# A change to a kernel

A Trainium2 kernel in raw Bass. Each change is traced through the code before it is run; then its result is given, and at the end why.

## The inputs

From the reference program:

~~~python
kernel_name = 'mk_conv_attn_hybrid_d4_conv_nchw512_r4_017889'
~~~

The reference program's inputs, by name, type and shape:

~~~text
x: float32 [8, 128, 16, 16]
L0_conv_Wq: float32 [16, 128]
L0_conv_bq: float32 [16]
L0_conv_Wk: float32 [16, 128]
L0_conv_bk: float32 [16]
L0_conv_Wv: float32 [128, 128]
L0_conv_bv: float32 [128]
L0_conv_gamma: float32 [1]
L0_conv_Wf: float32 [128, 128]
L0_conv_bn_w: float32 [128]
L0_conv_bn_b: float32 [128]
L0_conv_bn_mean: float32 [128]
L0_conv_bn_var: float32 [128]
L1_conv_Wq: float32 [64, 128]
L1_conv_bq: float32 [64]
L1_conv_Wk: float32 [64, 128]
L1_conv_bk: float32 [64]
L1_conv_Wv: float32 [128, 128]
L1_conv_bv: float32 [128]
L1_conv_Ws: float32 [16, 128]
L1_conv_bs: float32 [16]
L1_conv_We: float32 [16, 128]
L1_conv_be: float32 [16]
L2_attn_Wq: float32 [128, 128]
L2_attn_bq: float32 [128]
L2_attn_Wk: float32 [128, 128]
L2_attn_bk: float32 [128]
L2_attn_Wv: float32 [128, 128]
L2_attn_bv: float32 [128]
L2_attn_Wo: float32 [128, 128]
L2_attn_bo: float32 [128]
L2_ffn_gate_w: float32 [128, 8]
L2_ffn_gate_b: float32 [8]
L2_ffn_w1: float32 [8, 128, 512]
L2_ffn_b1: float32 [8, 512]
L2_ffn_w2: float32 [8, 512, 128]
L2_ffn_b2: float32 [8, 128]
L3_attn_Wq: float32 [128, 128]
L3_attn_Wkv: float32 [128, 256]
L3_attn_Wo: float32 [128, 128]
L3_attn_bo: float32 [128]
L3_ffn_router_w: float32 [128, 8]
L3_ffn_w1: float32 [8, 128, 256]
L3_ffn_w2: float32 [8, 256, 128]
L3_ffn_w3: float32 [8, 128, 256]
~~~

## The kernel

This version passes the check below. Parts that the changes do not touch are left out, as marked.

~~~python
from contextlib import ExitStack
import numpy as np
import concourse.bass as bass
from concourse import mybir
F32 = mybir.dt.float32
F32R = mybir.dt.float32r
BF16 = mybir.dt.bfloat16
ALU = mybir.AluOpType
ACT = mybir.ActivationFunctionType
AX = mybir.AxisListType
P = 128
B = 8
N = 256
S = N // P
T = B * N
# ... lines 16 to 18 left out
E = 8
# ... lines 20 to 22 left out
CH = 512
NCH = T // CH
BLK = B * P
# ... lines 26 to 30 left out
LN_EPS = 1e-5
# ... lines 32 to 46 left out
class Chain:
    def __init__(self, engine, sem):
        self.engine, self.sem, self.base, self.n, self.total = engine, sem, None, 0, 0
    def done(self, ins):
        ins.then_inc(self.sem, 1)
        self.n += 1
        return ins
    def wait(self):
        if self.base is None:
            self.engine.wait_ge(self.sem, self.total + self.n)
        else:
            self.engine.wait_ge(self.sem, self.base + self.n)
# ... lines 59 to 65 left out
def build(nc, a, out):
    ctx = ExitStack()
    with ctx:
        def sb(name, shape, dt=F32):
            return ctx.enter_context(nc.sbuf_tensor(name, shape, dt))
        def sem(name):
            return ctx.enter_context(nc.semaphore(name))
        ps = ctx.enter_context(nc.psum_tensor("ps", [P, 8, CH], F32))
# ... lines 74 to 76 left out
        def wc(name, lo=0, hi=None, rows=P):
            x, y = AT[name]
            return w[0:rows, x + lo:(y if hi is None else x + hi)]
        ident = wc("ident")
        identb = sb("identb", [P, P], BF16)
        t = sb("t", [P, S, B, P])
        halfs = sb("halfs", [P, B])
# ... lines 84 to 87 left out
        mv = sb("mv", [P, S, B, 2])
        var = sb("var", [P, S, B])
        rstd = sb("rstd", [P, S, B])
# ... lines 91 to 101 left out
        s_w, s_w2, s_id = sem("packed_loaded"), sem("rest_loaded"), sem("identb_ready")
        s_set_pe, s_set_v, s_set_p = sem("setup_pe"), sem("setup_dve"), sem("setup_pool")
        s_rot = sem("rotated_ready")
        dve_s, pool_s = sem("dve_steps"), sem("pool_steps")
# ... lines 106 to 130 left out
        m = {n: sem("l01_" + n) for n in names}
        block = room.enter_context(nc.Block())
        chv, chp = Chain(None, dve_s), Chain(None, pool_s)
        def ln_moments(dve, ch, halves, images=range(B)):
            for s in halves:
                for b in images:
                    k = dve.bn_stats(stats[:, s, b, :], t[:, s, b, :])
            ch.done(k)
            ch.wait()
            for s in halves:
                for b in images:
                    k = dve.bn_aggr(mv[:, s, b, :], stats[:, s, b, :])
            ch.done(k)
# ... lines 144 to 169 left out
        def _(pool):
# ... lines 171 to 179 left out
            pool.tensor_tensor(bn_s[:], wc("bn_w"), bn_inv[:], ALU.mult).then_inc(s_set_p, 1)
# ... lines 181 to 197 left out
            pool.sem_inc(s_rot, 1)
        @block.tensor
        def _(pe):
            pe.wait_ge(s_w, 16)
            pe.matmul(ps[:, 0, 0:P], wc("Wv0"), wc("Wf0"), start=True, stop=True)
            pe.matmul(ps[:, 0, P:P + 1], wc("Wf0"), wc("bv0"), start=True, stop=True).then_inc(s_set_pe, 1)
            pe.wait_ge(s_set_v, 2)
            def keep_busy(bank, n):
                for _ in range(n):
                    pe.matmul(bank, ident, w[:, 0:CH], start=True, stop=True)
            def projections(p):
                pe.wait_ge(m[f"xs{p}"], 16)
                pe.matmul(bank(p, 0)[0:3 * KD], wc("Wqk0"), xs[:, p, :], start=True, stop=True).then_inc(m["qkp"], 1)
# ... lines 211 to 251 left out
            def keys1(p):
                pe.wait_ge(m["pr"], L + p + 1)
                pe.matmul(bank(p, 0)[0:KD], wc("We1"), x1[:, p, :], start=True, stop=True).then_inc(m["kep"], 1)
# ... lines 255 to 272 left out
            def tokens(p):
# ... lines 274 to 276 left out
                x.then_inc(m["tp"], 1)
            in_step((projections, energies, transposes, fused, projections1(0), projections1(1), keys1))
            staggered(((energies1, 0), (transposes1, 2), (attended1, 3), (tokens, 4)))
            pe.wait_ge(s_rot, 1)
# ... lines 281 to 283 left out
        def _(act):
            act.wait_ge(s_set_v, 3)
            act.preload_act_table(ACT.Exp)
            def queries_keys(p):
                act.wait_ge(m["qkp"], p + 1)
                act.activation(q0[:, p, :], bank(p, 0)[0:KD], ACT.Identity, bias=wc("bq0", rows=KD)).then_inc(m["qk0"], 1)
                act.activation(k0[:, p, :], bank(p, 0)[2 * KD:3 * KD], ACT.Identity, bias=wc("bk0", rows=3 * KD)[2 * KD:]).then_inc(m["qk0"], 1)
# ... lines 291 to 295 left out
            def copy(p):
                act.wait_ge(m["atp"], 2 * p + 1)
                act.activation(AT0[:, p, 0:2, :], bank(p, 0).rearrange("p (a b) -> p a b", a=2), ACT.Copy).then_inc(m["at0a"], 1)
# ... lines 299 to 301 left out
            def keys1(p):
                act.wait_ge(m["kep"], p + 1)
                act.activation(ke1[:, p, :], bank(p, 0)[0:KD], ACT.Identity, bias=wc("be1", rows=KD)).then_inc(m["ke"], 1)
            def gate_exp(p):
                act.wait_ge(m["z"], p + 1)
                act.activation(g1[:, p, :], g1[:, p, :], ACT.Exp, scale=-1.0 / QK1).then_inc(m["ez"], 1)
# ... lines 308 to 312 left out
            def tokens(p):
                act.wait_ge(m["tp"], p + 1)
                act.activation(t[:, :, 2 * p:2 * p + 2, :].rearrange("p s b c -> p b s c"),
                               bank(p, 1).rearrange("p (b s c) -> p b s c", b=2, s=2), ACT.Copy).then_inc(m["tdone"], 1)
# ... lines 317 to 320 left out
        def _(dve):
            chv.engine = dve
            dve.wait_ge(s_w, 16)
            dve.tensor_copy(identb[:], ident).then_inc(s_id, 1)
            dve.wait_ge(s_set_pe, 1)
            dve.tensor_scalar(gM[:], ps[:, 0, 0:P], wc("gamma"), None, ALU.mult).then_inc(s_set_v, 1)
            dve.tensor_scalar(bn_t[:], ps[:, 0, P:P + 1], wc("gamma"), wc("bn_mean"), ALU.mult, ALU.subtract).then_inc(s_set_v, 1)
            dve.wait_ge(s_set_p, 1)
            dve.wait_ge(s_set_v, 2)
            dve.tensor_scalar(bn_t[:], bn_t[:], bn_s[:], wc("bn_b"), ALU.mult, ALU.add).then_inc(s_set_v, 1)
# ... lines 331 to 345 left out
            def projected1(half):
                def step(p):
                    dve.wait_ge(m["prp"], L * half + p + 1)
                    dve.tensor_tensor(pr1[:, p, 2 * half:2 * half + 2], banks(p)[:, :, 0:272],
                                      wc("bias1")[:, None].to_broadcast([P, 2, 272]), ALU.add).then_inc(m["pr"], 1)
                return step
            def gate_sums(p):
# ... lines 353 to 355 left out
                dve.tensor_reduce(g1[:, p, :], qk1[:, p], AX.X, ALU.add).then_inc(m["z"], 1)
# ... lines 357 to 375 left out
            def attended1(p):
                dve.wait_ge(m["vp"], p + 1)
                dve.tensor_tensor(x2[:, p, :], x1[:, p, :], bank(p, 0), ALU.add).then_inc(m["x2"], 1)
# ... lines 379 to 384 left out
        xc = sb("xc", [P, S, B, P])
        lnT = sb("lnT", [P, S, BLK])
        xH = sb("xH", [P, T], F32R)
        xL = sb("xL", [P, T], F32R)
        acc = sb("acc", [P, T])
# ... lines 390 to 396 left out
        ln = {n: sem("ln_" + n) for n in "var rst nrm".split()}
        def ln_variance(dve, ch, s):
            ch.wait()
            dve.tensor_scalar(var[:, s, :], mv[:, s, :, 1], LN_EPS, None, ALU.add).then_inc(ln["var"], 1)
        def ln_pool(pool, n, s):
            pool.wait_ge(ln["var"], S * n + s + 1)
            pool.tensor_tensor(rstd[:, s, :], var[:, s, :], halfs[:], ALU.pow).then_inc(ln["rst"], 1)
        def ln_apply(dve, n, s):
            dve.wait_ge(ln["rst"], S * n + s + 1)
            for b in range(B):
                k = dve.tensor_scalar(xc[:, s, b, :], t[:, s, b, :], mv[:, s, b, 0:1], rstd[:, s, b:b + 1], ALU.subtract, ALU.mult)
            k.then_inc(ln["nrm"], 1)
        def add_bias(pool, n, name, done):
            for s in range(S):
                pool.wait_ge(ln["nrm"], S * n + s + 1)
                ts = t[:, s]
                pool.tensor_tensor(ts, ts, wc(name)[:, None].to_broadcast([P, B, P]), ALU.add).then_inc(done, 1)
        def keep_busy(pe, bank, n):
            for _ in range(n):
                pe.matmul(ps[:, bank, :], ident, w[:, 0:CH], start=True, stop=True)
        def flat(banks):
            return banks.rearrange("p a b -> p (a b)")
        def ln_transposes(pe, n, done, s, bank=0, each=B):
            pe.wait_ge(ln["nrm"], S * n + s + 1)
            for b in range(B):
                x = pe.transpose(ps[:, bank + 2 * s + b // 4, (b % 4) * P:(b % 4 + 1) * P], xc[:, s, b, :], ident)
                if b % each == each - 1:
                    x.then_inc(done, 1)
        m2 = {n: sem("at2_" + n) for n in "ltp lt qp kp vp q kc vc ep e pn pp red wp wd pred ot op done".split()}
# ... lines 426 to 441 left out
        def _(pool):
            for s in range(S):
                ln_pool(pool, 0, s)
# ... lines 445 to 463 left out
            ln_pool(pool, 1, 0)
        @block2.scalar
        def _(act):
            act.preload_act_table(ACT.Exp)
            def normalised(s, g):
                act.wait_ge(m2["ltp"], 2 * s + g + 1)
                act.activation(lnT[:, s, g * CH:(g + 1) * CH], ps[:, LB2 + 2 * s + g, :], ACT.Copy).then_inc(m2["lt"], 1)
            def keys(s):
                for g in range(2):
                    act.wait_ge(m2["kp"], 2 * s + g + 1)
                    act.activation(qkv[:, s, 4 * g:4 * g + 4, P:2 * P], ps[:, KB2 + g, :].rearrange("p (i n) -> p i n", i=4), ACT.Copy).then_inc(m2["kc"], 1)
            def values(s):
                act.wait_ge(m2["vp"], s + 1)
                act.activation(qkv[:, s, :, 2 * P:3 * P], eight(VB2[s]), ACT.Copy).then_inc(m2["vc"], 1)
            def exponentials(s):
                act.wait_ge(m2["ep"], s + 1)
                act.activation(sc2[:, s], sc2[:, s], ACT.Exp).then_inc(m2["e"], 1)
            def sums(s):
                act.wait_ge(m2["pred"], B * (s + 1))
                act.activation(oT2[:, s, :], flat(ps[:, OTB2:OTB2 + 2, :]), ACT.Identity, bias=wc("bv2")).then_inc(m2["ot"], 1)
# ... lines 484 to 496 left out
        def _(pe):
            def column(s, i):
                return lnT[:, s, i * P:(i + 1) * P]
# ... lines 500 to 509 left out
            def values(s):
                for i in range(B):
                    x = pe.matmul(ps[:, VB2[s] + i // 4, (i % 4) * P:(i % 4 + 1) * P], column(s, i), wc("Wqkv2", 2 * P, 3 * P), start=True, stop=True)
                x.then_inc(m2["vp"], 1)
            def final_bias(s):
                for g in range(2):
                    pe.matmul(ps[:, FB2[s] + g, :].rearrange("p (i n) -> p i n", i=4), ones[:],
                              wc("bo2", rows=1)[:, None].to_broadcast([1, 4, P]), start=True, stop=False)
            def final(s):
                pe.wait_ge(m2["ot"], s + 1)
                for g in range(2):
                    for b in range(4):
                        x = pe.matmul(ps[:, FB2[s] + g, b * P:(b + 1) * P], oT2[:, s, (4 * g + b) * P:(4 * g + b + 1) * P], wc("Wo2"),
                                      start=False, stop=b == 3)
                x.then_inc(m2["op"], 1)
            def sums(s):
                if s:
                    pe.wait_ge(m2["ot"], s)
                for q in range(B):
                    weighted_there(pe, s, q)
                    o = ps[:, OTB2 + q // 4, (q % 4) * P:(q % 4 + 1) * P]
                    for k in range(B):
                        x = pe.matmul(o, pw[:, q, k, :], ident, start=k == 0, stop=k == B - 1)
                    x.then_inc(m2["pred"], 1)
            keep_busy(pe, OTB2, 2)
            ln_transposes(pe, 0, m2["ltp"], 0, LB2, 4)
            pe.wait_ge(m2["lt"], 2)
            queries(0)
            keys(0)
            ln_transposes(pe, 0, m2["ltp"], 1, LB2, 4)
            values(0)
            pe.wait_ge(m2["lt"], 4)
# ... lines 542 to 556 left out
            keep_busy(pe, OTB2, 3)
# ... lines 558 to 560 left out
        def _(dve):
            chv.engine = dve
            def projected(s):
                dve.wait_ge(m2["qp"], s + 1)
                dve.tensor_tensor(qkv[:, s, :, 0:P], eight(QB2), bb2[:, :, 0:P], ALU.add).then_inc(m2["q"], 1)
            def products(s):
# ... lines 567 to 569 left out
                for q in range(B):
# ... lines 571 to 574 left out
                    else:
                        if own_before is not None:
# ... lines 577 to 588 left out
            def over_width(s, q, src):
                return dve.tensor_reduce(sc2[:, s, q], src.rearrange("p k (h d) -> p k h d", h=H), AX.X, ALU.add)
            def centre(s):
# ... lines 592 to 595 left out
                dve.tensor_tensor(sc, sc, mx2[:, s][:, :, None].to_broadcast([P, B, B, H]), ALU.subtract).then_inc(m2["ep"], 1)
            def normalise(s):
                dve.wait_ge(m2["e"], s + 1)
                chv.done(dve.tensor_reduce(mx2[:, s], sc2[:, s].rearrange("p q k h -> p q h k"), AX.X, ALU.add))
# ... lines 600 to 604 left out
            def add(s):
                dve.wait_ge(m2["op"], s + 1)
                ts = t[:, s]
                dve.tensor_tensor(ts, ts, ps[:, FB2[s]:FB2[s] + 2, :].rearrange("p a (b c) -> p (a b) c", c=P), ALU.add).then_inc(m2["done"], 1)
            for s in range(S):
                ln_variance(dve, chv, s)
            for s in range(S):
                ln_apply(dve, 0, s)
# ... lines 613 to 622 left out
            add(0)
            dve.wait_ge(m2["done"], 1)
            ln_moments(dve, chv, [0])
            ln_variance(dve, chv, 0)
            ln_apply(dve, 1, 0)
            add(1)
# ... lines 629 to 660 stand in the diff
        def summed(c):
            return (E - 2) * NCH + LAST_ORDER.index((1, c)) + 1 + FREE_ACC
        def gate_feature_major(xT, s):
            return xT[:].rearrange("p (b s n) -> p b s n", b=B, s=S)[:, :, s, :]
        def experts(layer, w_in, n_up, hid, gate_w, gate_b):
            hc = hid // P
# ... lines 667 to 670 left out
            lg = own(f"lg_{layer}", [P, R, E])
            pg = own(f"pg_{layer}", [P, R, E])
            gmx = own(f"gmx_{layer}", [P, R])
            cmp = own(f"cmp_{layer}", [P, R, E, E])
# ... lines 675 to 680 left out
            hraw = own(f"hraw_{layer}", [P, 2, hc, CH])
            hH = own(f"hH_{layer}", [P, 2, hc, CH], F32R)
            hL = own(f"hL_{layer}", [P, 2, hc, CH], F32R)
            yg = own(f"yg_{layer}", [P, 2, CH])
            def rounds(engine):
                for k in range(2 * NCH):
                    yield 0, k, False
                with engine.Fori(1, E // 2 - 1) as j:
                    for k in range(2 * NCH):
                        yield j, k, False
                for k in range(2 * NCH):
                    yield E // 2 - 1, k, True
            z = {n: sem(f"ex{layer}_" + n) for n in "split wH hp act hm hH hl yp yg acc".split()}
            zw = [[sem(f"ex{layer}_{n}{p}") for n in ("w", "ga", "gb")] for p in range(2)]
            fin = {n: sem(f"fin{layer}_" + n) for n in "tp done st".split()}
            nn = 1 + layer
            blk = room.enter_context(nc.Block())
            @blk.sync
            def _(sp):
                def weights(j, p):
                    sp.wait_ge(z["split"], 2 * j + p + 1)
                    sp.dma_start(wraw[:, p, :], w_in[bass.ds(2 * j + p, 1)].rearrange("e p n -> p (e n)")).then_inc(zw[p][0], 16)
                def gates(j, p):
                    e = 2 * j + p
                    sp.wait_ge(z["yg"], NCH * e + 1)
# ... lines 706 to 710 left out
                sp.wait_ge(gs["gT"], layer + 1)
                for s in range(S):
                    sp.dma_start(gd[layer].rearrange("e (b s n) -> s b e n", b=B, s=S)[s], gT[s * B * E:(s + 1) * B * E, :]).then_inc(gs["st"], 16)
                sp.wait_ge(gs["st"], 16 * S * (layer + 1))
                gates(0, 0)
                gates(0, 1)
                with sp.Fori(1, E // 2) as j:
# ... lines 718 to 720 left out
                if layer == 1:
                    for c in range(NCH):
                        sp.wait_ge(z["acc"], summed(c))
                        sp.dma_start(out.rearrange("b c n -> c b n")[:, 2 * c:2 * c + 2, :],
                                     acc[:, c * CH:(c + 1) * CH].rearrange("c (b n) -> c b n", b=2)).then_inc(fin["st"], 16)
                    sp.wait_ge(fin["st"], 16 * NCH)
            @blk.gpsimd
            def _(pool):
                pool.sem_inc(z["split"], FREE_W)
                chp.engine = pool
# ... lines 731 to 739 stand in the diff
                lower(0, 0)
                if layer == 0:
                    for i, (name, wh, wl) in enumerate((("Wq3", wq3H, wq3L), ("Wk3", wk3H, wk3L), ("Wv3", wv3H, wv3L))):
                        pool.wait_ge(w3["h"], i + 1)
                        pool.tensor_tensor(wl[:], wc(name), wh[:].bitcast(F32), ALU.subtract).then_inc(w3["l"], 1)
                    pool.wait_ge(w3["h"], 4)
                    pool.tensor_tensor(wtmp[:], wc("Wo3"), wo3[:, 0], ALU.subtract).then_inc(w3["r"], 1)
                    pool.wait_ge(w3["r"], 1)
                    pool.wait_ge(w3["h"], 5)
                    pool.tensor_tensor(wo3[:, 2], wtmp[:], wo3[:, 1], ALU.subtract).then_inc(w3["o"], 1)
                    chp.done(pool.tensor_copy(bo3p[:, 0], wc("bo3", rows=3)))
                    chp.wait()
                    chp.done(pool.tensor_tensor(bo3r[:], wc("bo3", rows=3), bo3p[:, 0], ALU.subtract))
# ... lines 753 to 755 left out
                    chp.done(pool.tensor_tensor(bo3p[:, 2], bo3r[:], bo3p[:, 1], ALU.subtract))
                    chp.wait()
                    for i in range(3):
                        chp.done(pool.tensor_scalar(bo3p[:, i], bo3p[:, i], wc("ident", i, i + 1, rows=3), None, ALU.mult))
                    chp.wait()
                    chp.done(pool.tensor_tensor(bo3s[:], bo3p[:, 0], bo3p[:, 1], ALU.add))
                    chp.wait()
                    chp.done(pool.tensor_tensor(bo3s[:], bo3s[:], bo3p[:, 2], ALU.add))
                    chp.wait()
                with pool.Fori(0, E // 2 - 1) as j:
                    lower(j, 1)
                    lower(j + 1, 0)
                lower(E // 2 - 1, 1)
                if layer == 0:
                    pair_pool(pool, 0)
# ... lines 771 to 787 stand in the diff
                    act.wait_ge(w3["r"], 1)
                    act.activation(wo3[:, 1], wtmp[:], ACT.Copy).then_inc(w3["h"], 1)
                act.preload_act_table(ACT.Gelu if layer == 0 else ACT.Silu)
                for j, k, last in rounds(act):
                    item = 2 * NCH * j + k
                    act.wait_ge(z["hl"], 2 * (item - 1) + FREE_H)
                    def high(g):
# ... lines 795 to 797 left out
                        act.activation(hH[:, k % 2, 2 * g:2 * g + 2, :], hraw[:, k % 2, 2 * g:2 * g + 2, :], ACT.Copy).then_inc(z["hH"], 1)
# ... lines 799 to 807 left out
                    if layer == 1:
                        act.wait_ge(z["yp"], item - 1 + FREE_Y)
                        for h in range(hc):
                            act.wait_ge(z["hm"], item * hc + h + 1)
                            act.activation(hH[:, k % 2, h, :], hraw[:, k % 2, h, :], ACT.Copy).then_inc(z["hH"], 1)
                    if isinstance(j, int) and item == 0:
                        act.wait_ge(gs["gp"], layer + 1)
                        act.activation(gT[:], ps[:, 7, 0:P], ACT.Copy).then_inc(gs["gT"], 1)
                if layer == 0:
                    pair_high(act, 0)
# ... lines 818 to 850 stand in the diff
                    item, (p, c) = 2 * NCH * j + k, place(k, last)
                    xa, xb = xH[:, c * CH:(c + 1) * CH], xL[:, c * CH:(c + 1) * CH]
                    if c == 0:
                        pe.wait_ge(z["split"], 2 * j + p + 1 + FREE_W)
                    for h in range(hc):
                        if not (isinstance(item, int) and item == 0):
# ... lines 857 to 864 left out
                def down(j, k, last):
                    item, p = 2 * NCH * j + k, place(k, last)[0]
# ... lines 867 to 875 left out
                def sums_transposed(c):
                    pe.wait_ge(z["acc"], summed(c))
                    for i in range(4):
                        x = pe.transpose(ps[:, 6 + c % 2, i * P:(i + 1) * P], acc[:, c * CH + i * P:c * CH + (i + 1) * P], ident)
                    x.then_inc(fin["tp"], 1)
                up(0, 0, False)
                for j, k, last in rounds(pe):
                    if not (last and k == 2 * NCH - 1):
                        up(j, k + 1, last)
                    if isinstance(j, int) and j == 0 and k == 0:
                        gates_transposed()
                    down(j, k, last)
                    if layer == 0 and last and k in (NCH, NCH + 1):
                        sums_transposed(k - NCH)
                    if layer == 0 and last and k == NCH + 2:
                        pair_transposes(pe, 0)
                if layer == 0:
                    pair_transposes(pe, 1)
            @blk.vector
            def _(dve):
                chv.engine = dve
                half = hc // 2
                def upper(j, p):
                    dve.wait_ge(zw[p][0], 16 * (j + 1))
                    if not isinstance(j, int) or j > 0:
                        dve.wait_ge(z["yp"], NCH * (2 * j + p - 1) + FREE_Y)
                        dve.wait_ge(z["yg"], NCH * (2 * j + p - 1) + FREE_Y)
                    if layer == 0:
                        dve.tensor_copy(bias[:, p, :], wraw[:, p, wcols:])
                    dve.tensor_copy(wH[:, p, 0:wcols], wraw[:, p, 0:wcols]).then_inc(z["wH"], 1)
# ... lines 906 to 920 stand in the diff
                    dve.tensor_tensor(gate_feature_major(xL, s), lnv, gate_feature_major(xH, s).bitcast(F32), ALU.subtract).then_inc(gs["xl"], 1)
                dve.wait_ge(gs["lgp"], layer + 1)
                lgb = ps[:, 6, 0:R * E].rearrange("p (r e) -> p r e", r=R)
                if gate_b is None:
                    chv.done(dve.tensor_copy(lg[:], lgb))
                else:
                    chv.done(dve.tensor_tensor(lg[:], lgb, wc(gate_b)[:, None].to_broadcast([P, R, E]), ALU.add))
# ... lines 928 to 930 left out
                dve.tensor_tensor(lg[:], lg[:], gmx[:, :, None].to_broadcast([P, R, E]), ALU.subtract).then_inc(gs["ep"], 1)
                dve.wait_ge(gs["e"], layer + 1)
                chv.done(dve.tensor_reduce(gmx[:], pg[:], AX.X, ALU.add))
# ... lines 934 to 936 left out
                chv.done(dve.tensor_tensor(pg[:], pg[:], gmx[:, :, None].to_broadcast([P, R, E]), ALU.mult))
                chv.wait()
                for i in range(E):
# ... lines 940 to 943 left out
                    if i + 1 < E:
                        k = dve.tensor_tensor(cmp[:, :, i, i + 1:E], pg[:, :, i + 1:E], expert_i(E - 1 - i), ALU.is_gt)
                chv.done(k)
                def multiplied_up(j, k):
                    item = 2 * NCH * j + k
# ... lines 949 to 954 left out
                chv.done(dve.tensor_reduce(lg[:], cmp[:], AX.X, ALU.add))
                chv.wait()
                k = dve.scalar_tensor_tensor(lg[:], lg[:], TOPK - 0.5, pg[:], ALU.is_lt, ALU.mult)
                if layer == 0:
                    k.then_inc(gs["g"], 1)
                else:
                    chv.done(k)
                    chv.wait()
                    chv.done(dve.tensor_reduce(gmx[:], lg[:], AX.X, ALU.add))
# ... lines 964 to 966 left out
                    dve.tensor_tensor(lg[:], lg[:], gmx[:, :, None].to_broadcast([P, R, E]), ALU.mult).then_inc(gs["g"], 1)
                def add_sums(c):
                    dve.wait_ge(fin["tp"], c + 1)
                    tc = t[:, :, 2 * c:2 * c + 2, :].rearrange("p s b c -> p b s c")
                    dve.tensor_tensor(tc, tc, ps[:, 6 + c % 2, :].rearrange("p (b s c) -> p b s c", b=2, s=2), ALU.add).then_inc(fin["done"], 1)
                def moments_of_sums(c):
                    dve.wait_ge(fin["done"], c + 1)
                    ln_moments(dve, chv, range(S), (2 * c, 2 * c + 1))
                def gated(j, k, last):
                    item, (p, c) = 2 * NCH * j + k, place(k, last)
# ... lines 977 to 979 left out
                    dve.wait_ge(z["acc"], item - 1 + FREE_ACC)
                    gsl = G[:, p, c * CH:(c + 1) * CH]
                    if layer == 0:
                        dve.scalar_tensor_tensor(yg[:, k % 2, :], ps[:, 4 + k % 2, :], bias[:, p, hc:hc + 1],
                                                 gsl, ALU.add, ALU.mult).then_inc(z["yg"], 1)
                    else:
                        dve.tensor_tensor(yg[:, k % 2, :], ps[:, 4 + k % 2, :], gsl, ALU.mult).then_inc(z["yg"], 1)
                def added(j, k, last):
                    item, c = 2 * NCH * j + k, place(k, last)[1]
                    ac = acc[:, c * CH:(c + 1) * CH]
                    dve.wait_ge(z["yg"], item + 1 + FREE_Y)
                    dve.tensor_tensor(ac, ac, yg[:, k % 2, :], ALU.add).then_inc(z["acc"], 1)
                def before(step, j, k, last):
                    if k > 0:
# ... lines 994 to 1000 stand in the diff
                        multiplied_up(j, k)
                    late = layer == 0 or (isinstance(j, int) and item == 1)
                    if not late:
                        before(gated, j, k, last)
                    for g in range(2):
                        src, hi = hraw[:, k % 2, g * half:(g + 1) * half, :], hH[:, k % 2, g * half:(g + 1) * half, :]
                        dve.wait_ge(z["hH"], 2 * item + g + 1)
                        dve.tensor_tensor(hL[:, k % 2, g * half:(g + 1) * half, :], src, hi.bitcast(F32), ALU.subtract).then_inc(z["hl"], 1)
# ... lines 1009 to 1015 left out
                    if k == NCH + 1 and not last:
                        upper(j + 1, 0)
                    if layer == 0 and last and k in (NCH + 1, NCH + 2):
                        add_sums(k - NCH - 1)
                        moments_of_sums(k - NCH - 1)
                        pair_variance(dve, chv, k - NCH - 1)
                    if layer == 0 and last and k in (NCH + 2, NCH + 3):
                        pair_apply(dve, k - NCH - 2)
                if layer == 0:
                    pair_low(dve, 0)
                gated(E // 2 - 1, 2 * NCH - 1, True)
                added(E // 2 - 1, 2 * NCH - 1, True)
                if layer == 0:
                    pair_low(dve, 1)
# ... lines 1030 to 1045 left out
        m3 = {n: sem("at3_" + n) for n in
              "sm sa vp vf v0 vr v prj pru prl sp sb sub ex p tp pt op o otp ot fp done".split()}
        block4 = room.enter_context(nc.Block())
        QKB, TB, SB, OB, FB = 0, 1, 2, 6, 7
        def images(engine, step, around=None):
# ... lines 1051 to 1062 left out
        def there(b, g):
            return not isinstance(b, int) or b < B
# ... lines 1065 to 1071 left out
        def _(pool):
            pair_pool(pool, 2)
            pair_pool(pool, 3)
            def split_values(b):
# ... lines 1076 to 1081 left out
                pool.wait_ge(m3["v0"], 2 * b + 1)
                pool.tensor_tensor(r, v, vp3[:, b, :, :, 0, :], ALU.subtract).then_inc(m3["vr"], 1)
                pool.wait_ge(m3["vr"], b + 1)
                pool.tensor_copy(vp3[:, b, :, :, 1, :], r).then_inc(m3["v0"], 1)
                pool.wait_ge(m3["v0"], 2 * b + 2)
                pool.tensor_tensor(vp3[:, b, :, :, 2, :], r, vp3[:, b, :, :, 1, :], ALU.subtract).then_inc(m3["v"], 1)
            split_values(0)
# ... lines 1089 to 1094 stand in the diff
            def upper(b, g, part, bank=QKB):
                act.wait_ge(m3["prj"], 4 * b + 2 * g + part + 1)
                dst, scale = ((q3H, DH ** -0.5), (k3H, 1.0))[part]
                act.activation(dst[:, g, :], ps[:, bank, part * N:(part + 1) * N], ACT.Copy, scale=scale).then_inc(m3["pru"], 1)
            def rounded(b, g):
                i = 4 * b + g
                act.wait_ge(m3["sp"], i + 1)
                if not (isinstance(b, int) and i < 2):
                    act.wait_ge(m3["ex"], 4 * (i - 1))
                act.activation(s3[:, g % 2], ps[:, SB + 2 * (g % 2):SB + 2 * (g % 2) + 2, :].rearrange("p a (s n) -> p (a s) n", s=2), ACT.Copy).then_inc(m3["sb"], 1)
            def exponentials(b, g):
                i = 4 * b + g
                act.wait_ge(m3["sub"], 4 * i + 4)
                if not (isinstance(b, int) and i < 2):
                    act.wait_ge(m3["tp"], i - 1)
                with nc.allow_low_precision(reason="the reference's sum here is bfloat16; the accumulator itself is float32"):
                    for r in range(4):
                        act.activation(p3[:, g % 2, r, :], s3[:, g % 2, r, :], ACT.Exp, accum_out=smb3[:, g, r:r + 1]).then_inc(m3["ex"], 1)
            def evacuate(b, g):
                i = 4 * b + g
                act.wait_ge(m3["tp"], i + 1)
                if not (isinstance(b, int) and i < 2):
                    act.wait_ge(m3["op"], i - 1)
                act.activation(pT3[:, g % 2].rearrange("p h k n -> p (h k n)"), psb(TB), ACT.Copy).then_inc(m3["pt"], 1)
            for n in range(4):
                upper(*fragment(0, 0, n), bank=n)
            def values_out(c, n):
                act.wait_ge(m3["vp"], c + n)
                act.activation(v3f[:, 2 * c:2 * (c + n)].rearrange("p b s c -> p (b s c)"), flat(ps[:, 4 + c:4 + c + n, :]), ACT.Copy).then_inc(m3["vf"], 1)
# ... lines 1124 to 1127 left out
            pair_high(act, 2)
            exponentials(0, 0)
            pair_high(act, 3)
            def step(b, g, first):
# ... lines 1132 to 1135 left out
                if there(*fragment(b, g, 5)[:2]):
                    upper(*fragment(b, g, 5))
                if there(*ahead(b, g, 1)):
                    exponentials(*ahead(b, g, 1))
                if first and g == 0:
                    values_out(2, 1)
# ... lines 1142 to 1147 stand in the diff
            pe.wait_ge(w3["o"], 1)
            pe.wait_ge(c3["xl"], 2)
            def project(b, g, part, bank=QKB):
                n = 4 * b + 2 * g + part
                if not (isinstance(b, int) and n < 4):
                    pe.wait_ge(m3["prl"], n)
                xa, xb = xH[:, bass.ds(b * N, N)], xL[:, bass.ds(b * N, N)]
# ... lines 1155 to 1159 left out
            def scores(b, g):
# ... lines 1161 to 1163 left out
                if not (isinstance(b, int) and i < 2):
                    pe.wait_ge(m3["sb"], i - 1)
                for h in (2 * g, 2 * g + 1):
                    r, q = 32 * (h % 4), h // 4
                    for s in range(S):
                        o = ps[:, SB + 2 * (g % 2) + h % 2, s * N:(s + 1) * N]
# ... lines 1170 to 1172 left out
            def transposed(b, g):
                i = 4 * b + g
                pe.wait_ge(m3["p"], 4 * i + 4)
                if not (isinstance(b, int) and i == 0):
# ... lines 1177 to 1182 left out
                x.then_inc(m3["tp"], 1)
            def values(b, g):
# ... lines 1185 to 1188 left out
                if g % 2 == 0 and not (isinstance(b, int) and i == 0):
# ... lines 1190 to 1197 left out
            def out_transposed(b):
                pe.wait_ge(m3["o"], 2 * b + 2)
                if not (isinstance(b, int) and b == 0):
# ... lines 1201 to 1214 left out
            def project_values(c):
                if c >= 2:
                    pe.wait_ge(c3["xl"], c + 1)
                for i in range(4):
                    o, cols = ps[:, 4 + c, i * P:(i + 1) * P], slice(c * CH + i * P, c * CH + (i + 1) * P)
                    pe.matmul(o, xH[:, cols], wv3H[:], start=True, stop=False)
                    pe.matmul(o, xL[:, cols], wv3H[:], start=False, stop=False)
                    x = pe.matmul(o, xH[:, cols], wv3L[:], start=False, stop=True)
                x.then_inc(m3["vp"], 1)
            def sums_transposed(c):
                for i in range(4):
                    x = pe.transpose(ps[:, 6 + c % 2, i * P:(i + 1) * P], acc[:, c * CH + i * P:c * CH + (i + 1) * P], ident)
# ... lines 1227 to 1238 left out
            pair_transposes(pe, 2)
            project(*fragment(0, 0, 5))
            pair_transposes(pe, 3)
            def step(b, g, first):
# ... lines 1243 to 1250 left out
                    values(*((b, g - 1) if g else (b - 1, 3)))
                if g == 1 and not first:
                    out_transposed(b - 1)
                if g == 2 and not first:
                    final(b - 1)
                transposed(b, g)
# ... lines 1257 to 1265 stand in the diff
            def lower(b, g, part, bank=QKB):
                dve.wait_ge(m3["pru"], 4 * b + 2 * g + part + 1)
                src = ps[:, bank, part * N:(part + 1) * N]
                if part == 0:
                    x = dve.scalar_tensor_tensor(q3L[:, g, :], src, DH ** -0.5, q3H[:, g, :].bitcast(F32), ALU.mult, ALU.subtract)
                else:
                    x = dve.scalar_tensor_tensor(k3S[:, g, :], k3H[:, g, :].bitcast(F32), wc("kmask"), src, ALU.mult, ALU.add)
                x.then_inc(m3["prl"], 1)
            def centre(b, g):
                dve.wait_ge(m3["sb"], 4 * b + g + 1)
# ... lines 1276 to 1279 left out
                for r in range(4):
                    dve.tensor_scalar(s3[:, g % 2, r, :], s3[:, g % 2, r, :], mx3[:, g, r:r + 1], None, ALU.subtract).then_inc(m3["sub"], 1)
# ... lines 1282 to 1287 left out
            def evacuate(b, g):
                i = 4 * b + g
                dve.wait_ge(m3["tp"], i + 1)
                dve.wait_ge(m3["op"], i - 1)
                dve.tensor_copy(pT3[:, g % 2].rearrange("p h k n -> p (h k n)"), psb(TB)).then_inc(m3["pt"], 1)
            def gather(b, half):
                dve.wait_ge(m3["op"], 4 * b + 2 * half + 2)
                if half == 0 and (not isinstance(b, int) or b > 0):
                    dve.wait_ge(m3["otp"], b)
                with nc.allow_low_precision(reason="the reference's output here is bfloat16; the sum itself is float32"):
                    dve.tensor_reduce(by_head(o3b[:])[:, :, 4 * half:4 * half + 4, :],
                                      ps[:, OB, 0:384].rearrange("p (s h a d) -> p s h d a", s=S, h=4, a=3),
                                      AX.X, ALU.add).then_inc(m3["o"], 1)
            def copy_out(b):
                dve.wait_ge(m3["otp"], b + 1)
                if not isinstance(b, int) or b > 0:
                    dve.wait_ge(m3["fp"], b)
                dve.tensor_copy(oT3[:], psb(FB)[:, 0:N]).then_inc(m3["ot"], 1)
            def add(b):
                dve.wait_ge(m3["fp"], b + 1)
                tb = t[:, :, bass.ds(b, 1), :].rearrange("p s b c -> p s (b c)")
                dve.tensor_tensor(tb, tb, ps[:, FB, 0:N].rearrange("p (s c) -> p s c", s=S), ALU.add).then_inc(m3["done"], 1)
            def add_sums(c):
# ... lines 1311 to 1316 stand in the diff
                add_sums(c)
                dve.wait_ge(m3["sa"], c - 1)
                ln_moments(dve, chv, range(S), (2 * c, 2 * c + 1))
                pair_variance(dve, chv, c)
            pair_apply(dve, 2)
            centre(0, 0)
            lower(*fragment(0, 0, 4))
            pair_low(dve, 2)
            pair_apply(dve, 3)
            def step(b, g, first):
                if there(*ahead(b, g, 1)):
# ... lines 1328 to 1333 stand in the diff
                if there(*fragment(b, g, 5)[:2]):
                    lower(*fragment(b, g, 5))
                if g == 0 and not first:
                    gather(b - 1, 1)
                if g == 1 and not first:
                    copy_out(b - 1)
                if g == 2:
                    gather(b, 0)
                if g == 3 and not first:
                    add(b - 1)
            def count(b):
                if b is None:
                    chv.end(B - 3)
# ... lines 1347 to 1354 stand in the diff
def _layout(inp):
    def rows(v):
        return np.tile(np.asarray(v).reshape(1, -1), (P, 1))
    def col(v):
        v = np.asarray(v).reshape(-1, 1)
        return np.concatenate([v, np.zeros((P - len(v), 1), np.float32)])
# ... lines 1361 to 1364 left out
        return np.repeat(x.reshape(P, H, 1, DH), 2, axis=2).reshape(P, 2 * H * DH)
# ... lines 1366 to 1370 left out
    parts = {
# ... lines 1372 to 1376 left out
        "Wo3": inp["L3_attn_Wo"], "router3": inp["L3_ffn_router_w"], "ident": np.eye(P),
# ... lines 1378 to 1388 left out
    def down(x, hid):
        return x.reshape(E, hid // P, P, P).transpose(0, 2, 1, 3).reshape(E, P, hid)
    ex2 = np.concatenate([inp["L2_ffn_w1"], down(inp["L2_ffn_w2"], F2), inp["L2_ffn_b1"].reshape(E, F2 // P, P).transpose(0, 2, 1),
# ... lines 1392 to 1404 left out
~~~

## The check

Each version is built for the chip and then run in the instruction-level simulator with its race detector on. The run must end, and the outputs must be finite and agree with the reference within bounds. A version can fail by a data race, a semaphore race, a deadlock, NaN or inf, wrong values, a read of memory that it has not written, or a refusal by the build. The simulator fills memory that was never written with NaN and refuses most reads of bytes that still belong to an earlier tile. The race detector takes semaphore waits and drains, with what follows from them, as order. Queue order serves between TensorE's matmuls and transposes, except in the row-tile case below; on another engine it does not order a compute instruction's write after an earlier compute instruction's read, whatever the distance. It also counts as data races, when nothing orders them, two engines on one PSUM bank and 32-partition quadrant, reads included; two matmuls from different row tiles of one tiling mode into one bank and quadrant; and two Pool instructions in which different Q7 cores both read or both write the same 16 partitions, the cores being counted from each operand's start partition. A wait on an engine's compute instruction covers its earlier compute instructions. Most reads of SBUF or PSUM bytes last written under another tensor's name are refused, padding included.

## Change 1, to the kernel above

~~~diff
--- before.py
+++ after.py
@@ -629,32 +629,44 @@
         gs = {n: sem("gate_" + n) for n in "ltp lt xl lgp ep e g gp gT st".split()}
         w3 = {n: sem("w3_" + n) for n in "h l r o".split()}
         c3 = {n: sem("chunk3_" + n) for n in "var rst nrm tp xh xl".split()}
+        c4 = {n: sem("chunk4_" + n) for n in "var rst nrm tp xh xl lt rtp acc".split()}
         def pair(x, c):
             return x[:, :, 2 * c:2 * c + 2]
-        def pair_variance(dve, ch, c):
+        def pair_variance(dve, ch, c, cs=c3):
             ch.wait()
-            dve.tensor_scalar(pair(var, c), pair(mv, c)[:, :, :, 1], LN_EPS, None, ALU.add).then_inc(c3["var"], 1)
-        def pair_pool(pool, c):
-            pool.wait_ge(c3["var"], c + 1)
-            pool.tensor_tensor(pair(rstd, c), pair(var, c), halfs[:, 0:4].rearrange("p (s b) -> p s b", s=S), ALU.pow).then_inc(c3["rst"], 1)
-        def pair_apply(dve, c):
-            dve.wait_ge(c3["rst"], c + 1)
+            dve.tensor_scalar(pair(var, c), pair(mv, c)[:, :, :, 1], LN_EPS, None, ALU.add).then_inc(cs["var"], 1)
+        def pair_pool(pool, c, cs=c3):
+            pool.wait_ge(cs["var"], c + 1)
+            pool.tensor_tensor(pair(rstd, c), pair(var, c), halfs[:, 0:4].rearrange("p (s b) -> p s b", s=S), ALU.pow).then_inc(cs["rst"], 1)
+        def pair_apply(dve, c, cs=c3):
+            dve.wait_ge(cs["rst"], c + 1)
             for s in range(S):
                 for b in (2 * c, 2 * c + 1):
                     k = dve.tensor_scalar(xc[:, s, b, :], t[:, s, b, :], mv[:, s, b, 0:1], rstd[:, s, b:b + 1], ALU.subtract, ALU.mult)
-            k.then_inc(c3["nrm"], 1)
-        def pair_transposes(pe, c):
-            pe.wait_ge(c3["nrm"], c + 1)
+            k.then_inc(cs["nrm"], 1)
+        def pair_bank(c, cs):
+            return ps[:, c if cs is c4 else 6 + c % 2, :]
+        def pair_transposes(pe, c, cs=c3):
+            pe.wait_ge(cs["nrm"], c + 1)
             for i in range(4):
-                x = pe.transpose(ps[:, 6 + c % 2, i * P:(i + 1) * P], xc[:, i % 2, 2 * c + i // 2, :], ident)
-            x.then_inc(c3["tp"], 1)
-        def pair_high(act, c):
-            act.wait_ge(c3["tp"], c + 1)
-            act.activation(xH[:, c * CH:(c + 1) * CH], ps[:, 6 + c % 2, :], ACT.Copy).then_inc(c3["xh"], 1)
-        def pair_low(dve, c):
-            dve.wait_ge(c3["xh"], c + 1)
+                x = pe.transpose(pair_bank(c, cs)[:, i * P:(i + 1) * P], xc[:, i % 2, 2 * c + i // 2, :], ident)
+            x.then_inc(cs["tp"], 1)
+        def pair_high(act, c, cs=c3):
+            act.wait_ge(cs["tp"], c + 1)
+            act.activation(xH[:, c * CH:(c + 1) * CH], pair_bank(c, cs), ACT.Copy).then_inc(cs["xh"], 1)
+        def pair_low(dve, c, cs=c3):
+            dve.wait_ge(cs["xh"], c + 1)
             cols = slice(c * CH, (c + 1) * CH)
-            dve.tensor_tensor(xL[:, cols], ps[:, 6 + c % 2, :], xH[:, cols].bitcast(F32), ALU.subtract).then_inc(c3["xl"], 1)
+            dve.tensor_tensor(xL[:, cols], pair_bank(c, cs), xH[:, cols].bitcast(F32), ALU.subtract).then_inc(cs["xl"], 1)
+        def pair_columns(c):
+            return lnT[:].rearrange("p s n -> p (s n)")[:, c * CH:(c + 1) * CH]
+        def tokens_transposed(pe, c, bank):
+            for i in range(4):
+                x = pe.transpose(ps[:, bank, i * P:(i + 1) * P], t[:, i % 2, 2 * c + i // 2, :], ident)
+            x.then_inc(c4["rtp"], 1)
+        def tokens_out(act, c, bank):
+            act.wait_ge(c4["rtp"], c + 1)
+            act.activation(acc[:, c * CH:(c + 1) * CH], ps[:, bank, :], ACT.Copy).then_inc(c4["acc"], 1)
         LAST_ORDER = ((0, 0), (0, 1), (1, 0), (1, 1), (0, 2), (0, 3), (1, 2), (1, 3))
         def place(k, last):
             return LAST_ORDER[k] if last else (k // NCH, k % NCH)
@@ -731,9 +743,10 @@
                 chp.done(pool.memset(cmp[:], 0.0))
                 if layer == 0:
                     pool.memset(acc[:], 0.0).then_inc(s_rot, 1)
-                for s in range(S):
-                    if layer == 1 or s == 1:
-                        ln_pool(pool, nn, s)
+                if layer == 0:
+                    ln_pool(pool, nn, 1)
+                else:
+                    pair_pool(pool, 3, c4)
                 def lower(j, p):
                     pool.wait_ge(z["wH"], 2 * j + p + 1)
                     pool.tensor_tensor(wL[:, p, 0:wcols], wraw[:, p, 0:wcols], wH[:, p, 0:wcols].bitcast(F32), ALU.subtract).then_inc(z["split"], 1)
@@ -771,17 +784,21 @@
                     pair_pool(pool, 1)
             @blk.scalar
             def _(act):
-                act.preload_act_table(ACT.Exp)
                 if layer == 0:
+                    act.preload_act_table(ACT.Exp)
                     for name, wh in (("Wq3", wq3H[:]), ("Wk3", wk3H[:]), ("Wv3", wv3H[:]), ("Wo3", wo3[:, 0])):
                         act.activation(wh, wc(name), ACT.Copy).then_inc(w3["h"], 1)
-                if layer == 1:
+                if layer == 0:
+                    for s in range(S):
+                        act.wait_ge(gs["ltp"], s + 1)
+                        act.activation(lnT[:, s, :], flat(ps[:, 2 * s:2 * s + 2, :]), ACT.Copy).then_inc(gs["lt"], 1)
+                else:
                     for c in range(NCH):
-                        act.wait_ge(fin["tp"], c + 1)
-                        act.activation(acc[:, c * CH:(c + 1) * CH], ps[:, 4 + c, :], ACT.Copy).then_inc(fin["done"], 1)
-                for s in range(S):
-                    act.wait_ge(gs["ltp"], S * layer + s + 1)
-                    act.activation(lnT[:, s, :], flat(ps[:, 2 * s:2 * s + 2, :]), ACT.Copy).then_inc(gs["lt"], 1)
+                        if c == 2:
+                            tokens_out(act, 3, 7)
+                        act.wait_ge(c4["tp"], c + 1)
+                        act.activation(pair_columns(c), pair_bank(c, c4), ACT.Copy).then_inc(c4["lt"], 1)
+                        pair_high(act, c, c4)
                 act.wait_ge(gs["ep"], layer + 1)
                 act.activation(pg[:], lg[:], ACT.Exp).then_inc(gs["e"], 1)
                 if layer == 0:
@@ -818,33 +835,39 @@
                     pair_high(act, 1)
             @blk.tensor
             def _(pe):
-                if layer == 1:
+                LGB = 6
+                def logits(r, columns):
+                    return pe.matmul(ps[:, LGB, r * E:(r + 1) * E], columns, wc(gate_w), start=True, stop=True)
+                if layer == 0:
+                    for s in range(S):
+                        ln_transposes(pe, nn, gs["ltp"], s)
+                        if s == 0:
+                            keep_busy(pe, 5, 2)
+                        pe.wait_ge(gs["lt"], s + 1)
+                        for b in range(B):
+                            x = logits(s * B + b, lnT[:, s, b * P:(b + 1) * P])
+                        keep_busy(pe, 5, 1 + s)
+                else:
+                    pair_transposes(pe, 0, c4)
+                    pair_transposes(pe, 1, c4)
+                    tokens_transposed(pe, 3, 7)
+                    keep_busy(pe, 4, 1)
+                    pair_transposes(pe, 2, c4)
+                    pair_transposes(pe, 3, c4)
                     for c in range(NCH):
+                        pe.wait_ge(c4["lt"], c + 1)
                         for i in range(4):
-                            x = pe.transpose(ps[:, 4 + c, i * P:(i + 1) * P], t[:, i % 2, 2 * c + i // 2, :], ident)
-                        x.then_inc(fin["tp"], 1)
-                LGB = 6
-                if layer == 1:
-                    keep_busy(pe, 0, 2)
-                for s in range(S):
-                    ln_transposes(pe, nn, gs["ltp"], s)
-                    if layer == 1 and s == 0:
-                        pe.wait_ge(fin["done"], NCH)
-                    if layer == 0 and s == 0:
-                        keep_busy(pe, 5, 2)
-                    if layer == 0 or s == 1:
-                        for g in ((s,) if layer == 0 else range(S)):
-                            pe.wait_ge(gs["lt"], S * layer + g + 1)
-                            for b in range(B):
-                                r = g * B + b
-                                x = pe.matmul(ps[:, LGB, r * E:(r + 1) * E], lnT[:, g, b * P:(b + 1) * P], wc(gate_w), start=True, stop=True)
-                    if layer == 0:
-                        keep_busy(pe, 5, 1 + s)
+                            x = logits(i % 2 * B + 2 * c + i // 2, pair_columns(c)[:, i * P:(i + 1) * P])
                 x.then_inc(gs["lgp"], 1)
                 def gates_transposed():
                     pe.wait_ge(gs["g"], layer + 1)
+                    if layer == 1:
+                        pe.wait_ge(c4["acc"], NCH)
                     pe.transpose(ps[:, 7, 0:P], lg[:].rearrange("p r e -> p (r e)"), ident).then_inc(gs["gp"], 1)
-                pe.wait_ge(gs["xl"], S * (layer + 1))
+                if layer == 0:
+                    pe.wait_ge(gs["xl"], S)
+                else:
+                    pe.wait_ge(c4["xl"], NCH)
                 pe.sem_inc(z["yp"], FREE_Y)
                 def up(j, k, last):
                     j, k = (j, k) if k < 2 * NCH else (j + 1, 0)
@@ -906,15 +929,20 @@
                 dve.sem_inc(z["hl"], FREE_H)
                 dve.sem_inc(z["yg"], FREE_Y)
                 dve.sem_inc(z["acc"], FREE_ACC)
-                halves = (0, 1) if layer == 1 else (1,)
-                for s in halves:
-                    ln_moments(dve, chv, [s])
-                    ln_variance(dve, chv, s)
-                for s in halves:
-                    ln_apply(dve, nn, s)
+                if layer == 0:
+                    ln_moments(dve, chv, [1])
+                    ln_variance(dve, chv, 1)
+                    ln_apply(dve, nn, 1)
+                else:
+                    ln_moments(dve, chv, range(S), (6, 7))
+                    pair_variance(dve, chv, 3, c4)
+                    for c in range(1, NCH):
+                        pair_apply(dve, c, c4)
                 upper(0, 0)
-                for s in range(S):
-                    dve.wait_ge(gs["lt"], S * layer + s + 1)
+                for c in range(NCH if layer == 1 else 0):
+                    pair_low(dve, c, c4)
+                for s in range(S if layer == 0 else 0):
+                    dve.wait_ge(gs["lt"], s + 1)
                     lnv = lnT[:, s, :].rearrange("p (b n) -> p b n", b=B)
                     chv.done(dve.tensor_copy(gate_feature_major(xH, s), lnv))
                     chv.wait()
@@ -994,7 +1022,7 @@
                         step(j, k - 1, last)
                     elif not (isinstance(j, int) and j == 0):
                         step(j - 1, 2 * NCH - 1, False)
-                dve.wait_ge(s_rot if layer == 0 else fin["done"], 2 if layer == 0 else NCH)
+                dve.wait_ge(s_rot if layer == 0 else c4["acc"], 2 if layer == 0 else NCH)
                 for j, k, last in rounds(dve):
                     item = 2 * NCH * j + k
                     if layer == 1 and not (isinstance(j, int) and item == 0):
@@ -1089,6 +1117,8 @@
             for b in range(1, B):
                 pool.wait_ge(m3["sb"], 4 * b + 1)
                 split_values(b)
+            for c in range(3):
+                pair_pool(pool, c, c4)
         @block4.scalar
         def _(act):
             act.preload_act_table(ACT.Exp)
@@ -1142,6 +1172,8 @@
                     values_out(3, 1)
             images(act, step)
             evacuate(B - 1, 3)
+            for c in range(3):
+                tokens_out(act, c, SB + c)
         @block4.tensor
         def _(pe):
             pe.wait_ge(w3["l"], 3)
@@ -1257,9 +1289,14 @@
                 if there(*fragment(b, g, 6)[:2]):
                     project(*fragment(b, g, 6))
             images(pe, step)
+            pe.wait_ge(m3["sb"], 4 * B)
+            pe.wait_ge(m3["done"], 6)
+            tokens_transposed(pe, 0, SB)
             values(B - 1, 3)
+            tokens_transposed(pe, 1, SB + 1)
             out_transposed(B - 1)
             final(B - 1)
+            tokens_transposed(pe, 2, SB + 2)
         @block4.vector
         def _(dve):
             chv.engine = dve
@@ -1311,6 +1348,10 @@
                 dve.wait_ge(m3["sm"], c - 1)
                 tc = t[:, :, 2 * c:2 * c + 2, :].rearrange("p s b c -> p b s c")
                 dve.tensor_tensor(tc, tc, ps[:, 6 + c % 2, :].rearrange("p (b s c) -> p b s c", b=2, s=2), ALU.add).then_inc(m3["sa"], 1)
+            def finished(c):
+                dve.wait_ge(m3["done"], 2 * c + 2)
+                ln_moments(dve, chv, range(S), (2 * c, 2 * c + 1))
+                pair_variance(dve, chv, c, c4)
             for n in range(4):
                 lower(*fragment(0, 0, n), bank=n)
             for c in (2, 3):
@@ -1328,6 +1369,8 @@
                     centre(*ahead(b, g, 1))
                 if first and g == 0:
                     pair_low(dve, 3)
+                if g == 3 and isinstance(b, int) and b == B - 1:
+                    finished(0)
                 if g == 3:
                     evacuate(b, 2)
                 normalise(b, g)
@@ -1347,8 +1390,11 @@
                 else:
                     chv.loop(b - 1, 12)
             images(dve, step, count)
+            finished(1)
+            finished(2)
             gather(B - 1, 1)
             copy_out(B - 1)
+            pair_apply(dve, 0, c4)
             add(B - 1)
         experts(1, a["ex3"], 2, F3, "router3", None)
         room.close()
~~~

### Trace

1. Hunks in order.
   - 629: adds nine semaphores `c4`. The pair helpers take `cs`, and `pair_bank` gives banks 0 to 3 for c4 and 6 + c%2 for c3. New helpers are `pair_columns` (lnT), `tokens_transposed` and `tokens_out` (acc).
   - 731: Pool in layer 1 runs only `pair_pool(pool, 3, c4)`.
   - 771: ACT in layer 1 copies by pair into lnT and xH, and pair 3 of the tokens into acc. The Exp preload becomes layer 0 only.
   - 818: PE in layer 1 transposes by pair, tokens go to bank 7, logits follow pair order, and there are new waits on `acc` and `xl`.
   - 906: DVE in layer 1 takes moments of images 6 and 7, applies pairs 1 to 3, and runs `pair_low` four times.
   - 994: the acc wait moves to `c4["acc"]`.
   - 1089: three `pair_pool` calls close Pool's block4 stream. 1142: three `tokens_out` calls close ACT's.
   - 1257: PE waits on `sb` and `done`, with token transposes into banks 2, 3 and 4.
   - 1311, 1328, 1347: DVE gains `finished(0..2)` and `pair_apply(dve, 0, c4)`.

2. Does layer 0 change? `ln_pool(pool, nn, 1)` equals the old loop's s == 1. PE still does the transposes, keeps bank 5 busy twice at s = 0, waits for `lt` at 1 and then 2, issues 8 logits, and keeps bank 5 busy 1 + s times. `keep_busy` does not rebind `x`, so `lgp` still rides on the last logit. With layer 0, `S * layer + s + 1` was s + 1 and `S * (layer + 1)` was S. c3 defaults leave banks 6 and 7. Layer 0 stands.

3. Which increments vanish for layer 1, and who waited on them? `gs["ltp"]`, `gs["lt"]`, `gs["xl"]`, `ln["nrm"]`, `fin["tp"]` and `fin["done"]` get none there. The printed waits were ACT's `ltp`, PE's `lt` and `xl`, DVE's `lt`, PE's `fin["done"]` and DVE's start of rounds. All are gone or replaced. `lgp`, `ep`, `e`, `g` and `gp` still get one increment per layer, matching `layer + 1`.

4. Does `finished(0)` get emitted exactly once? It needs b to be the Python int 7. The body of `images` is left out. Evidence: `there` limits integer b to below B, and `chv.end(B - 3)` closes a loop of 5 trips. A fragment index 4b + g + 6 at b = 6, g = 2 would be 32, which must be filtered at build time, so images 6 and 7 have to be unrolled. Image 7 is then an int, and `chv.end` has already run. Two extra `chv.done` calls per `finished` fall outside the loop's 12 per trip, and only DVE uses `dve_s`.

5. Counts of `c4`. `var`: `finished` 0, 1, 2 give 1, 2, 3, and layer 1 gives 4; Pool waits 1, 2, 3, then 4. `rst` goes 1 to 4; DVE waits 1 in block4, then 2, 3, 4. `nrm` and `tp` go 1 to 4 in c order. `rtp`: PE emits c = 0, 1, 2 in block4 and 3 in layer 1; ACT waits 1, 2, 3, 4. `acc` ends at 4, the value awaited as `NCH` (2048 / 512 = 4). Each semaphore has one incrementing engine, so no wait can be met by a mixed set.

6. Can block4's end hang? PE waits `sb` ≥ 32, which ACT reaches with `rounded(7, 3)` after scores PE issued inside its steps. It waits `done` ≥ 6, which is `add(5)` in DVE's step (6, 3). Neither needs `values(7, 3)`, which comes later on PE. ACT's `evacuate(7, 3)` waits `op` ≥ 30, met by values of i = 29. `finished(0)` waits `done` ≥ 2 with six adds already issued; `finished(2)` wants 6, with seven issued.

7. DVE's `pair_apply(dve, 0, c4)` waits for Pool, whose queue first finishes `split_values(7)` after `sb` ≥ 29. Those values feed PE's last image anyway, and Pool needs only `var` ≥ 1, posted by `finished(0)`. `add(7)` follows on DVE, and nothing on that path waits for it. `final(7)` needs `copy_out(7)`, which DVE issues before `pair_apply`. No cycle shows.

8. Do the token transposes collide in banks 2 to 4? These are the score banks, read by ACT's `rounded`, and all 32 reads are covered by `sb` ≥ 32. `centre` works on s3 in SBUF. DVE meanwhile uses banks 1, 6, 7 and 0. Scores ran in row tiles, but that same wait proves they completed before the full-row transposes. ACT reads bank 2 + c only after `rtp` ≥ c + 1, and PE does not return to that bank in block4.

9. Is t settled when PE reads it? Pairs 0, 1 and 2 are images 0 to 5, exactly the six adds behind `done` ≥ 6. DVE's `add(6)` and `add(7)` touch other image slices. Pair 3 is read in the next block, after both engines left block4.

10. ACT's writes to acc in block4: could PE's `sums_transposed(2)` still be reading columns of pair 2? Those transposes precede the token transposes on PE, and a wait on `rtp` covers PE's earlier instructions. Pairs 0 and 1 were read in layer 0's block. Ordered.

11. DVE's own writes after reads. `finished(2)` overwrites mv and stats of pair 2; c3's `pair_apply(dve, 2)` read that mv in this block. Issue order alone would not serve. Between them stands `pair_low(dve, 2)`, waiting `xh` ≥ 3, which follows ACT's wait on `tp`, which follows PE's wait on `nrm` posted by that apply; the chain closes it. The stats of pair 2 were read by an earlier `bn_aggr` whose `ch.wait()` sits in `pair_variance`. `var` of pair 2 was read by Pool before `rst` 3, which DVE awaited. Pool's new write of rstd pair 2 waits `var` ≥ 3, posted after DVE's old reads. Pairs 0 and 1 were last touched a block earlier, so xc of pair 0 is free too.

12. Layer 1 PSUM: pair transposes take banks 0 to 3, tokens bank 7, logits bank 6, `keep_busy` bank 4. ACT reads bank c twice, then posts `xh`; DVE's `pair_low` reads it after `xh` ≥ c + 1, so the two readers of one bank are ordered. `up` begins after `xl` ≥ 4, which covers ACT's reads, xH and xL. `gates_transposed` overwrites bank 7 after `acc` ≥ 4, past ACT's read of it. `tensor_tensor` there has one PSUM and one SBUF input, which the Trainium skill's PSUM page allows (at most one tensor input from PSUM).

13. Layout: `pair_transposes` orders columns image first, then s, the (b s n) order that `gate_feature_major` names for xH. Logit r is `i % 2 * B + 2 * c + i // 2`: c = 0 gives 0, 8, 1, 9; c = 3 gives 6, 14, 7, 15. That is s * B + b, all 16 rows once. acc takes the same order as the old code. lnT flattened is 2 × 1024 = 2048 columns, filled by four pairs before the logits, each after `lt` ≥ c + 1.

14. The dropped preload: block4 preloads Exp and its printed functions are Copy and Exp, so the set is still active at layer 1's Exp. The ScalarE page warns that a function absent from the active set gives garbage, but also says the compiler back end places a load before each activation that needs one. No buffers are added, and the visible semaphore lists leave nine more well below 256, the count on the core, of which some are reserved.

15. Weighing: no fault met. The riskiest new access is the rewrite of mv for pair 2 on DVE, closed by `dve.wait_ge(cs["xh"], c + 1)`; next is the reuse of banks 2 to 4, closed by `pe.wait_ge(m3["sb"], 4 * B)`. The remaining doubt is the hidden body of `images`. The forecast is a pass.

Verdict before the run: it passes the check (chance of passing: 88 in 100).

### Result

The version passed the check. It also gave the right result on a Trainium2 chip.

## Why change 1 passed

A near version failed with a data race:

~~~text
PsumBankConflict: PSUM bank conflict (core 0): DVE READ(ps) and the earlier Activation READ(ps) both use PSUM bank 0, partitions 0-31, and nothing orders them: the earlier instruction is Activation instruction #495 and engine DVE is only synchronized with Activation instructions through #494.
Prior Instruction I-5049 : ACT Activation out=[dt.float32@lnT_set:[[2048, 128], [1, 512]]] in=[dt.float32@ps_set:[[4096, 128], [1, 512]], 0, 1, 0] func=ActivationFunctionType.Copy  update:S[chunk4_lt]++1
[cut]
~~~

From that version to this one:

~~~diff
--- before.py
+++ after.py
@@ -797,6 +797,7 @@
                         if c == 2:
                             tokens_out(act, 3, 7)
+                        act.wait_ge(c4["tp"], c + 1)
+                        act.activation(pair_columns(c), pair_bank(c, c4), ACT.Copy).then_inc(c4["lt"], 1)
                         pair_high(act, c, c4)
-                        act.activation(pair_columns(c), pair_bank(c, c4), ACT.Copy).then_inc(c4["lt"], 1)
                 act.wait_ge(gs["ep"], layer + 1)
                 act.activation(pg[:], lg[:], ACT.Exp).then_inc(gs["e"], 1)
~~~

The place where the near version broke is layer 1's shared read of each pair's bank. ACT reads `pair_bank(c, c4)` twice, once into `pair_columns(c)` and once in `pair_high`, and DVE's `pair_low` reads it too. The checker counts two engines on one bank and quadrant as a race, reads included. The PSUM page supports this: read against read on one bank and quadrant raises `PSUM_COLLISION`.

DVE's only order is `dve.wait_ge(cs["xh"], c + 1)`. A wait on an engine's compute instruction covers its earlier compute instructions, not later ones. In this version the lnT copy stands before `pair_high(act, c, c4)`, which posts `xh`, so the wait covers both ACT reads.

In the near version the lnT copy followed `pair_high`. Its message names that copy (writing `lnT_set`, updating `chunk4_lt`) as Activation #495, on bank 0, with DVE synchronized only through #494, likely `pair_high`'s copy. Bank 0 makes it pair 0. The moved line needs its own `act.wait_ge(c4["tp"], c + 1)`, because it no longer follows the wait inside `pair_high`.

On the other risks, `m3["sb"]` at 32 frees the score banks, `m3["done"]` at 6 settles images 0 to 5, and `c4["acc"]` at 4 guards bank 7.

The trace in hindsight. Step 12 decided it: "ACT reads bank c twice, then posts `xh`" is the order that the near version lacked. Step 15 ranked the mv rewrite and the score banks above it.

Step 3 is false in "The printed waits were": the list omits ACT's `fin["tp"]` wait and PE's `ln["nrm"]` wait inside `ln_transposes`. Its list of vanished increments also omits `ln["var"]` and `ln["rst"]`, whose waits were Pool's in `ln_pool` and DVE's in `ln_apply`. All of these waits are also gone from layer 1, so its conclusion stands.

Step 4 rested on the left-out body of `images`, step 10 on left-out calls of `sums_transposed`, and step 14's "well below 256" on a total that was never formed. The pass settles the build, the order and the values in the simulator; the chip run gave the right result too.

To carry over. When a change lets two engines read one PSUM bank, check that the second engine's wait covers the first engine's last read of that bank, not only an earlier one.
